# A change to a kernel

A Trainium2 kernel in raw Bass. Each change is traced through the code before it is run; then its result is given, and at the end why.

## The inputs

The reference program's inputs, by name, type and shape:

~~~text
x: float32 [32, 100, 256]
ctx_1024: float32 [32, 361, 256]
L0_attn_Wq_down: float32 [256, 1024]
L0_attn_Wk_down: float32 [256, 1024]
L0_attn_Wv_down: float32 [256, 1024]
L0_attn_Wq_up_c: float32 [64, 8]
L0_attn_Wq_up_e: float32 [64, 8]
L0_attn_Wk_up_c: float32 [64, 8]
L0_attn_Wk_up_e: float32 [64, 8]
L0_attn_Wv_up: float32 [64, 16]
L0_attn_Wc: float32 [256, 256]
L0_xattn_Wq: float32 [256, 256]
L0_xattn_bq: float32 [256]
L0_xattn_Wk: float32 [256, 256]
L0_xattn_bk: float32 [256]
L0_xattn_Wv: float32 [256, 256]
L0_xattn_bv: float32 [256]
L0_xattn_Wo: float32 [256, 256]
L0_xattn_bo: float32 [256]
L0_ffn_gate_w: float32 [64, 256]
L0_ffn_gate_b: float32 [64]
L0_ffn_w1: float32 [64, 176, 256]
L0_ffn_w2: float32 [64, 256, 176]
L0_ffn_w3: float32 [64, 176, 256]
L0_ffn_ws1: float32 [352, 256]
L0_ffn_ws2: float32 [256, 352]
L0_ffn_ws3: float32 [352, 256]
L1_attn_Wq: float32 [256, 256]
L1_attn_bq: float32 [256]
L1_attn_Wk: float32 [256, 256]
L1_attn_bk: float32 [256]
L1_attn_Wv: float32 [256, 256]
L1_attn_bv: float32 [256]
L1_attn_Wo: float32 [256, 256]
L1_attn_bo: float32 [256]
L1_xattn_Wqkv: float32 [768, 256]
L1_xattn_Wout: float32 [256, 256]
L1_xattn_b_out: float32 [256]
L1_xattn_Wgate: float32 [256, 256]
L1_xattn_b_gate: float32 [256]
L1_xattn_gamma: float32 [256]
L1_xattn_beta: float32 [256]
L1_ffn_norm1_w: float32 [256]
L1_ffn_w1: float32 [1024, 256]
L1_ffn_act_scale: float32 [1]
L1_ffn_act_bias: float32 [1]
L1_ffn_norm2_w: float32 [1024]
L1_ffn_w2: float32 [256, 1024]
~~~

## The kernel

This version passes the check below. Parts that the changes do not touch are left out, as marked.

~~~python
from contextlib import ExitStack
import numpy as np
import concourse.bass as bass
from concourse import mybir
F32 = mybir.dt.float32
F32R = mybir.dt.float32r
BF16 = mybir.dt.bfloat16
U32 = mybir.dt.uint32
ALU = mybir.AluOpType
ACT = mybir.ActivationFunctionType
AXIS_X = mybir.AxisListType.X
T = 100
D = 256
P = 128
KC = D // P
# ... lines 16 to 20 left out
LN_EPS = 1e-5
# ... lines 22 to 26 left out
    def before(i, u, j=0, steps=1):
# ... lines 28 to 37 left out
        self.eng, self.sem, self.i, self.per_iter, self.k = eng, sem, i, per_iter, 0
# ... lines 39 to 41 left out
    def wait(self, back=0):
# ... lines 43 to 51 left out
    def sb(self, name, shape, dt=F32):
        return self.ctx.enter_context(self.nc.sbuf_tensor(f"{self.stage}_{name}", shape, dt))
    def ps(self, name, shape, dt=F32):
        return self.ctx.enter_context(self.nc.psum_tensor(f"{self.stage}_{name}", shape, dt))
    def sem(self, name):
        self.semaphores.append(self.nc.alloc_semaphore(f"{self.stage}_{name}"))
        return self.semaphores[-1]
# ... lines 59 to 156 left out
class Norm:
# ... lines 158 to 163 left out
        self.mv = s.sb(tag + "mv", [rows, lots, 2])
        self.spare = s.sb(tag + "spare", [rows, 1])
        self.var = s.sb(tag + "var", [rows, lots])
        self.rstd = s.sb(tag + "rstd", [rows, lots])
        self.power = s.sb(tag + "power", [rows, lots])
        self.var_ready = s.sem(tag + "var_ready")
        self.rstd_ready = s.sem(tag + "rstd_ready")
        self.power_set = s.sem(tag + "power_set")
# ... lines 172 to 177 left out
    def steps_of(self, dve, links, i, sources, outs, out_ready):
        nc, mv = self.nc, self.mv
# ... lines 180 to 193 left out
def self_attention(nc, NB, x_in, x_out, w, later_weights):
    G = GROUPS
    E2 = DH // 2
    EXP_SCALE = float(DH) ** -0.5
    with ExitStack() as ctx:
# ... lines 199 to 237 left out
        const_ready, power_set = s.sem("const_ready"), s.sem("power_set")
# ... lines 239 to 242 left out
        qk_done, roped, copied, summed = (s.sem(n) for n in ("qk_done", "roped", "copied", "summed"))
        kq_turned, kqT_ready = s.sem("kq_turned"), s.sem("kqT_ready")
        scored, max_ready = s.sem("scored"), s.sem("max_ready")
# ... lines 246 to 255 left out
        with nc.Block() as block:
# ... lines 257 to 445 left out
            def _(act):
# ... lines 447 to 476 left out
                def exponential(b):
                    act.wait_ge(shifted, at(b, 1, 1))
                    act.wait_ge(av_done, at(later(b, -1), 1, 1))
                    nc.scalar.activation(prob[:].rearrange("p (h a) -> p h a", h=HPG), A[:T, :, 0:G * T], ACT.Exp,
                                         scale=EXP_SCALE).then_inc(exp_ready, 1)
# ... lines 482 to 547 left out
            def _(dve):
# ... lines 549 to 581 left out
                def add_residual(b):
# ... lines 583 to 594 left out
                    nc.vector.tensor_scalar(o_var[:], o_mv[:, 1:2], LN_EPS, None, ALU.add).then_inc(o_var_ready, 1)
                def finish(b):
# ... lines 597 to 599 left out
                    nc.vector.tensor_scalar(x_o[:, k, :], r[:], o_mv[:, 0:1], o_rstd[:], ALU.subtract, ALU.mult).then_inc(out_ready, 1)
# ... lines 601 to 612 left out
def cross_attention_strided(nc, NB, x_in, x_out, w, src_len, slot_rows, contrib, held):
# ... lines 614 to 623 left out
    with held.ctx:
# ... lines 625 to 651 left out
        mv = s.sb("mv", [T, 2, 2])
        var = s.sb("var", [T, 1])
        rstd = s.sb("rstd", [T, 2, 1])
        power = s.sb("power", [T, 1])
        ln_eps = s.sb("ln_eps", [T, 1])
# ... lines 657 to 659 left out
        S = s.ps("S", [P, LANES, 512])
# ... lines 661 to 663 left out
        zero_set, const_ready, power_set = (s.sem(n) for n in ("zero_set", "const_ready", "power_set"))
# ... lines 665 to 669 left out
        scored, first_max, max_ready, less_ready, prob_ready = (s.sem(n) for n in ("scored", "first_max", "max_ready", "less_ready", "prob_ready"))
        p_turned, pT_ready, av_done, rec_ready, y_ready = (s.sem(n) for n in ("p_turned", "pT_ready", "av_done", "rec_ready", "y_ready"))
        y_turned, yT_ready, o_done, xbo_ready, r_ready = (s.sem(n) for n in ("y_turned", "yT_ready", "o_done", "xbo_ready", "r_ready"))
        stats_ready, mv_ready, var_ready, rstd_ready, out_ready = (s.sem(n) for n in ("stats_ready", "mv_ready", "var_ready", "rstd_ready", "out_ready"))
# ... lines 674 to 684 left out
        with nc.Block() as block:
# ... lines 686 to 731 left out
            def _(pe):
# ... lines 733 to 737 left out
                def turn_rows(b):
                    k = b[1] % 2
                    pe.wait_ge(x_loaded[k], loads_of(b, 1))
# ... lines 741 to 746 left out
                def keys(b, g):
                    k = b[1] % 2
                    if g == 0:
                        pe.wait_ge(ctx_loaded[k], loads_of(b, 1))
# ... lines 751 to 842 left out
            def _(act):
# ... lines 844 to 847 left out
                def exponentials(b):
                    k = b[1] % 2
                    act.wait_ge(less_ready, at(b, 1, 1))
                    nc.scalar.activation(prob[:, k, :, 0:KPH - 1], prob[:, k, :, 0:KPH - 1], ACT.Exp, scale=SC)
                    nc.scalar.activation(prob[:, k, 0, KPH - 1:KPH], prob[:, k, 0, KPH - 1:KPH], ACT.Exp, scale=SC).then_inc(prob_ready, 1)
                def keys_out(b):
                    act.wait_ge(k_done, at(b, KC, 1))
                    act.wait_ge(scored, at(later(b, -1), 1, 1))
                    nc.scalar.activation(kT[:, 0].rearrange("p h s -> p (h s)"), K0[:, 0:NH * KPH], ACT.Identity, bias=bk[:, 0:1]).then_inc(k0_ready, 1)
                def y_out(b):
                    act.wait_ge(y_turned, at(b, 1, 1))
                    act.wait_ge(o_done, at(later(b, -1), 1, 1))
                    for g in range(KC):
                        last = nc.scalar.activation(yT[:, g, :], S[:, 2, g * T:(g + 1) * T], ACT.Identity, bias=bv[:, g:g + 1])
# ... lines 862 to 867 left out
                def queries_out(b):
                    act.wait_ge(q_done, at(b, 1, 1))
                    act.wait_ge(scored, at(later(b, -1), 1, 1))
                    for g in range(KC):
                        last = nc.scalar.activation(qT[:, g, :], QV[:, g * T:(g + 1) * T], ACT.Identity, bias=bq[:, g:g + 1])
# ... lines 873 to 895 left out
            def _(pool):
                for sem in (xbo_ready, rstd_ready):
                    pool.sem_inc(sem, LEAD)
                nc.gpsimd.memset(zero[:], 0.0).then_inc(zero_set, 1)
                nc.gpsimd.memset(ln_eps[:], LN_EPS)
                nc.gpsimd.memset(power[:], -0.5).then_inc(power_set, 1)
                nc.gpsimd.memset(prob[:], 0.0).then_inc(const_ready, 1)
                pool.wait_ge(power_set, 1)
                pool.wait_ge(w_in, W_ALL)
                def add_bias(b):
                    k = b[1] % 2
                    pool.wait_ge(res_loaded[k], loads_of(b, 1))
                    pool.wait_ge(r_ready, at(later(b, -2), 1, 1))
                    nc.gpsimd.tensor_tensor(x_bo[:, k, :], x_res[:, k, :], bo[:], ALU.add).then_inc(xbo_ready, 1)
                def root(b):
                    k = b[1] % 2
                    pool.wait_ge(var_ready, at(b, 1, 1))
                    pool.wait_ge(out_ready, at(later(b, -2), 1, 1))
                    nc.gpsimd.tensor_tensor(rstd[:, k, :], var[:], power[:], ALU.pow).then_inc(rstd_ready, 1)
# ... lines 915 to 921 left out
            def _(dve):
                for sem in (k1_ready, first_max, max_ready, less_ready, pT_ready, rec_ready, y_ready, r_ready, stats_ready, mv_ready, var_ready,
# ... lines 924 to 926 left out
                dve.wait_ge(power_set, 1)
                dve.wait_ge(w_in, W_ALL)
                def maxima(b):
# ... lines 930 to 933 left out
                    nc.vector.tensor_tensor(smax[:, 0, 0:1], smax[:, 0, 0:1], S[:T, 0, KPH - 1:KPH], ALU.max).then_inc(max_ready, 1)
                def less(b):
                    k = b[1] % 2
                    dve.wait_ge(max_ready, at(b, 1, 1))
                    dve.wait_ge(p_turned, at(later(b, -2), 1, 1))
                    nc.vector.tensor_tensor(of_lanes(k, 0, KPH - 1), scores(0, KPH - 1),
                                            smax[:].unsqueeze(3).to_broadcast([T, LANES, KC, KPH - 1]), ALU.subtract)
                    nc.vector.tensor_tensor(prob[:, k, 0, KPH - 1:KPH], S[:T, 0, KPH - 1:KPH], smax[:, 0, 0:1], ALU.subtract).then_inc(less_ready, 1)
# ... lines 942 to 949 left out
                def finish(b):
                    k = b[1] % 2
                    dve.wait_ge(rstd_ready, at(b, 1, 1))
                    dve.wait_ge(stored[k], 16 * (b[1] // 2) + 16 + b[0] * 16)
                    nc.vector.tensor_scalar(x_o[:, k, :], r[:, k, :], mv[:, k, 0:1], rstd[:, k, :], ALU.subtract, ALU.mult).then_inc(out_ready, 1)
# ... lines 955 to 960 left out
                def moments(b):
                    k = b[1] % 2
                    dve.wait_ge(r_ready, at(b, 1, 1))
                    dve.wait_ge(mv_ready, at(b, 1, 0))
                    nc.vector.bn_stats(stats[:], r[:, k, :]).then_inc(stats_ready, 1)
                    dve.wait_ge(stats_ready, at(b, 1, 1))
                    dve.wait_ge(out_ready, at(later(b, -2), 1, 1))
                    nc.vector.memset(spare[:], 0.0)
                    nc.vector.bn_aggr(mv[:, k, :], stats[:]).then_inc(mv_ready, 1)
                    dve.wait_ge(mv_ready, at(b, 1, 1))
                    dve.wait_ge(rstd_ready, at(b, 1, 0))
                    nc.vector.tensor_tensor(var[:], mv[:, k, 1:2], ln_eps[:], ALU.add).then_inc(var_ready, 1)
# ... lines 973 to 1007 left out
def route(nc, NB, x_in, w, slot_rows, xz, held, ffn):
    NT = NB * T // P
    M = FS // HC
    with held.ctx:
# ... lines 1012 to 1057 left out
        hot_ready, chosen_ready, counted, th_ready, h1_ready, hT_ready = (s.sem(n) for n in (
            "hot_ready", "chosen_ready", "counted", "th_ready", "h1_ready", "hT_ready"))
# ... lines 1060 to 1072 left out
        with nc.Block() as block:
            @block.sync
            def _(sp):
# ... lines 1076 to 1079 left out
                def again(b):
                    k = b[1] % 2
                    sp.wait_ge(scattered[k], loads_of(later(b, -2), TOPK))
# ... lines 1083 to 1102 left out
            def _(pe):
# ... lines 1104 to 1108 left out
                def turn_rows(b):
                    k = b[1] % 2
                    pe.wait_ge(x_loaded[k], loads_of(b, 1))
# ... lines 1112 to 1159 left out
            def _(act):
                for sem in (xT_ready, e_ready, th_ready):
# ... lines 1162 to 1167 left out
                def exponentials(b):
# ... lines 1169 to 1172 left out
                    nc.scalar.activation(e[:, k, :], GL[:, 0:EXPERTS], ACT.Exp, bias=nmax[:], accum_out=esum[:]).then_inc(e_ready, 1)
                def gates(b):
# ... lines 1175 to 1177 left out
                    nc.scalar.activation(th[:], H1[k][:HC, :], ACT.Tanh, scale=0.5).then_inc(th_ready, 1)
# ... lines 1179 to 1186 left out
            def _(pool):
                nc.gpsimd.memset(ones[:], 1.0).then_inc(ones_set, 1)
                pool.wait_ge(pad_set, 1)
                def scatter(b):
                    k = b[1] % 2
                    pool.wait_ge(routes_ready, at(b, 1, 1))
                    pool.wait_ge(again_loaded[k], loads_of(b, 2))
# ... lines 1194 to 1204 left out
            def _(dve):
# ... lines 1206 to 1253 left out
                def gate_hidden(b):
                    k = b[1] % 2
                    dve.wait_ge(th_ready, at(b, 1, 1))
# ... lines 1257 to 1289 left out
                def routes(b):
                    k = b[1] % 2
                    dve.wait_ge(slot_w_ready, at(b, 1, 1))
                    dve.wait_ge(scattered[k], loads_of(later(b, -2), TOPK))
# ... lines 1294 to 1296 left out
                def add_rows(b):
                    k = b[1] % 2
                    dve.wait_ge(z_done, at(b, 1, 1))
                    dve.wait_ge(again_loaded[k], loads_of(b, 2))
                    dve.wait_ge(z_stored[k], loads_of(later(b, -2), 1))
# ... lines 1302 to 1337 left out
                def ternary_weights():
# ... lines 1339 to 1352 left out
                    nc.vector.tensor_scalar(w1[:], w1[:], ROUND, 1.0, ALU.subtract, ALU.min).then_inc(ternary, 1)
                    nc.vector.tensor_scalar(w2[:], w2[:], ROUND, 1.0, ALU.subtract, ALU.min).then_inc(ternary, 1)
# ... lines 1355 to 1359 left out
def experts(nc, NB, w, slot_rows, contrib, held):
    with held.ctx:
        s, U = held.s, held.s.U
        done, before = counts(U)
# ... lines 1364 to 1383 left out
        xT_ready, th_ready, y_ready = s.sem("xT_ready"), s.sem("th_ready"), s.sem("y_ready")
# ... lines 1385 to 1387 left out
        with nc.Block() as block:
# ... lines 1389 to 1447 left out
            def _(act):
                for sem in (xT_ready, th_ready, y_ready):
                    act.sem_inc(sem, U)
                def body(i, first):
# ... lines 1452 to 1454 left out
                    for u in range(U):
                        act.wait_ge(up_done, done(i, u))
                        nc.scalar.activation(th[:, u, :], B[u][:, 0:FE], ACT.Tanh, scale=0.5).then_inc(th_ready, 1)
                    for u in range(U):
# ... lines 1459 to 1462 left out
                        nc.scalar.activation(y[:, u, :], B[u][:, 0:D], ACT.Copy, scale=sums[:, u, 0:1]).then_inc(y_ready, 1)
# ... lines 1464 to 1467 left out
            def _(dve):
# ... lines 1469 to 1496 left out
                def body(i, first):
                    read_records(i)
                    for u in range(U):
                        dve.wait_ge(th_ready, done(i, u))
# ... lines 1501 to 1512 left out
def linear_attention(nc, NB, xz, contrib, x_out, held):
    EPS = 1e-6
# ... lines 1515 to 1517 left out
    with held.ctx:
# ... lines 1519 to 1558 left out
        ln_eps = s.sb("ln_eps", [T, 4])
        flow_eps = s.sb("flow_eps", [P, 2 * KC * 2])
        minus = s.sb("minus", [T, 4])
        nmean = s.sb("nmean", [T, 4])
        shift = s.sb("shift", [T, 4])
        stats = s.sb("stats", [T, 4, 6])
        mv = s.sb("mv", [T, 4, 2])
        var = s.sb("var", [T, 4])
        rstd = s.sb("rstd", [T, 4])
# ... lines 1568 to 1570 left out
        ones_set, power_set, half_set = (s.sem(n) for n in ("ones_set", "power_set", "half_set"))
        xz_loaded, rows_loaded, stored = ([s.sem(f"{n}{k}") for k in range(2)] for n in ("xz_loaded", "rows_loaded", "stored"))
        halved, sixth_ready, third_ready, added = (s.sem(n) for n in ("halved", "sixth_ready", "third_ready", "added"))
        stats_ready, mv_ready, var_ready, rstd_ready = (s.sem(n) for n in ("stats_ready", "mv_ready", "var_ready", "rstd_ready"))
        x3_ready, kept, nmean_ready, shift_ready, x_turned, xT_ready = (s.sem(n) for n in ("x3_ready", "kept", "nmean_ready", "shift_ready", "x_turned", "xT_ready"))
        qk_done, th_ready, qk_ready, qke_ready = (s.sem(n) for n in ("qk_done", "th_ready", "qk_ready", "qke_ready"))
# ... lines 1577 to 1593 left out
        with nc.Block() as block:
# ... lines 1595 to 1622 left out
            def _(pool):
                for sem in (nmean_ready, rstd_ready, shift_ready):
# ... lines 1625 to 1629 left out
                nc.gpsimd.memset(ln_eps[:], LN_EPS)
                nc.gpsimd.memset(flow_eps[:], EPS)
                nc.gpsimd.memset(power[:], -0.5).then_inc(power_set, 1)
                pool.wait_ge(power_set, 1)
                def add_halves(b):
                    k = b[1] % 2
                    pool.wait_ge(rows_loaded[k], loads_of(b, 1))
                    nc.gpsimd.tensor_tensor(rows[:, k, :, 0:3, :], rows[:, k, :, 0:3, :], rows[:, k, :, 3:6, :], ALU.add).then_inc(halved, 1)
                def add_rows(b):
                    k = b[1] % 2
                    pool.wait_ge(halved, at(b, 1, 1))
                    pool.wait_ge(xz_loaded[k], loads_of(b, 1))
# ... lines 1642 to 1646 left out
                def roots(b, has):
                    four = slice(0 if has(2) else 2, 4 if has(-3) else 2)
                    pool.wait_ge(var_ready, at(b, 1, 1))
                    pool.wait_ge(shift_ready, at(later(b, -1), 1, 1))
                    nc.gpsimd.tensor_tensor(nmean[:, four], mv[:, four, 0], minus[:, four], ALU.mult).then_inc(nmean_ready, 1)
# ... lines 1652 to 1655 left out
                    nc.gpsimd.tensor_tensor(rstd[:, four], var[:, four], power[:, four], ALU.pow).then_inc(rstd_ready, 1)
                    pool.wait_ge(nmean_ready, at(b, 1, 1))
                    pool.wait_ge(rstd_ready, at(b, 1, 1))
                    nc.gpsimd.tensor_tensor(shift[:, four], nmean[:, four], rstd[:, four], ALU.mult).then_inc(shift_ready, 1)
# ... lines 1660 to 1667 left out
            def _(pe):
                for sem, per in ((x_turned, 1), (qk_done, KC), (v_done, 1), (qk_turned, 2), (den_done, 1), (ab_done, 1), (cons_done, 1),
                                 (esummed, 1), (kv_done, 1), (attended, 1), (y_turned, 1), (o_done, 1)):
                    pe.sem_inc(sem, per * LEAD)
# ... lines 1672 to 1682 left out
                def project(b, j):
                    half = j // 2
                    if j == 0:
                        pe.wait_ge(xT_ready, at(b, 1, 1))
                        pe.wait_ge(th_ready, at(later(b, -1), 2 * KC, 2 * KC))
# ... lines 1688 to 1772 left out
                def project_out(b):
                    pe.wait_ge(yT_ready, at(b, 1, 1))
                    pe.wait_ge(r_ready, at(later(b, -1), 1, 1))
                    if b[1] + 2 < NU:
                        pe.wait_ge(th_ready, at(later(b, 2), 2 * KC, 2 * KC))
# ... lines 1778 to 1815 left out
            def _(act):
                for sem, per in ((x3_ready, 1), (xT_ready, 1), (th_ready, 2 * KC), (qk_ready, 1), (qke_ready, 1), (tok_ready, 2), (ecs_ready, 1),
                                 (yT_ready, 1), (out_ready, 1), (alloc_ready, 1), (raised, 1)):
                    act.sem_inc(sem, per * LEAD)
                act.wait_ge(half_set, 1)
                def normalise(b):
                    k = b[1] % 2
                    act.wait_ge(shift_ready, at(later(b, -2), 1, 1))
                    act.wait_ge(x_turned, at(later(b, -2), 1, 1))
                    act.wait_ge(kept, at(later(b, -2), 1, 1))
                    for two in range(2):
                        last = nc.scalar.activation(x_3[:, k, two, :], acc[:, k, two, :], ACT.Identity, scale=rstd[:, two:two + 1],
                                                    bias=shift[:, two:two + 1])
                    last.then_inc(x3_ready, 1)
                def finish(b):
                    k = b[1] % 2
                    act.wait_ge(shift_ready, at(later(b, 3), 1, 1))
                    act.wait_ge(stored[k], 16 * (b[1] // 2) + 16 + b[0] * 16)
                    for two in range(2):
                        last = nc.scalar.activation(x_o[:, k, two, :], r[:, k, two, :], ACT.Identity, scale=rstd[:, 2 + two:3 + two],
                                                    bias=shift[:, 2 + two:3 + two])
# ... lines 1837 to 1841 left out
                def gates(b):
                    act.wait_ge(qk_ready, at(later(b, -1), 1, 1))
                    act.wait_ge(qke_ready, at(later(b, -1), 1, 1))
                    for j in range(2 * KC):
                        if j % 2 == 0:
                            act.wait_ge(qk_done, at(b, KC, j // 2 + 1))
                        nc.scalar.activation(th[:, j, :], X[1 + j // 2][:, (j % 2) * W2T:(j % 2 + 1) * W2T], ACT.Tanh,
                                             scale=0.5, bias=b_half[:, j:j + 1]).then_inc(th_ready, 1)
                def gates_e(b):
                    k = b[1] % 2
                    act.wait_ge(th_ready, at(b, 2 * KC, 2 * KC))
                    act.wait_ge(cons_done, at(later(b, -2), 1, 1))
                    act.wait_ge(attended, at(later(b, -2), 1, 1))
                    nc.scalar.activation(qk[:, k].rearrange("p j t -> p (j t)"), th[:].rearrange("p j t -> p (j t)"), ACT.Copy,
                                         scale=0.5, bias=0.5).then_inc(qk_ready, 1)
                    nc.scalar.activation(qke[:, k].rearrange("p j t -> p (j t)"), th[:].rearrange("p j t -> p (j t)"), ACT.Copy,
                                         scale=0.5, bias=0.5 + EPS).then_inc(qke_ready, 1)
# ... lines 1859 to 1865 left out
                def allocate(b):
# ... lines 1867 to 1869 left out
                    nc.scalar.activation(alloc[:], sink, ACT.Tanh, scale=0.5).then_inc(alloc_ready, 1)
                    act.wait_ge(comp_ready, at(later(b, -1), 1, 1))
                    nc.scalar.activation(wide(ecs[:]), wide(clipped[:]), ACT.Exp).then_inc(ecs_ready, 1)
                def raise_allocation(b):
                    act.wait_ge(alloc_ready, at(b, 1, 1))
                    nc.scalar.activation(wide(alloc[:]), wide(alloc[:]), ACT.Copy, bias=1.0).then_inc(raised, 1)
# ... lines 1876 to 1879 left out
                def body(b, has):
# ... lines 1881 to 1894 left out
                    if has(2):
                        normalise(later(b, 2))
# ... lines 1897 to 1900 left out
            def _(dve):
                for sem, per in ((kept, 1), (v_ready, 1), (summed, 1), (sums_ready, 1), (wt1_ready, 1),
                                 (inv_ready, 1), (wt2_ready, 1), (clip_ready, 1), (rec_ready, 1), (comp_ready, 1), (vc_ready, 1),
                                 (kv_ready, 1), (g_ready, 1), (y_ready, 1), (r_ready, 1)):
                    dve.sem_inc(sem, per * LEAD)
                for sem, per in ((stats_ready, 1), (mv_ready, 1), (var_ready, 1)):
                    dve.sem_inc(sem, per * (LEAD - 2))
                def moments(b, has):
# ... lines 1909 to 1916 left out
                    dve.wait_ge(shift_ready, at(later(b, -1), 1, 1))
                    for n, src in lots:
                        last = nc.vector.bn_stats(stats[:, n, :], src)
                    last.then_inc(stats_ready, 1)
                    dve.wait_ge(stats_ready, at(b, 1, 1))
                    nc.vector.memset(spare[:], 0.0)
                    for n, src in lots:
                        last = nc.vector.bn_aggr(mv[:, n, :], stats[:, n, :])
                    last.then_inc(mv_ready, 1)
                    dve.wait_ge(mv_ready, at(b, 1, 1))
                    four = slice(lots[0][0], lots[-1][0] + 1)
                    nc.vector.tensor_tensor(var[:, four], mv[:, four, 1], ln_eps[:, four], ALU.add).then_inc(var_ready, 1)
# ... lines 1929 to 2031 left out
                def begin(b, has):
                    if b[1] == FIRST:
                        dve.wait_ge(power_set, 1)
# ... lines 2035 to 2041 left out
def cross_attention(nc, NB, x_in, x_out, w, src_len, held):
    NCH = 3
    STEP = (src_len - 1) // NCH
    ROWS = STEP + 1
    assert STEP * NCH + 1 == src_len and ROWS <= P
    G = GROUPS
    LOTS = NCH + 1
    WIDE = src_len + ROWS
    H2 = DH // 2
    EXP_SCALE = float(DH) ** -0.5
    with held.ctx:
# ... lines 2053 to 2069 left out
        rows_t = s.sb("rows_t", [ROWS, 2, LOTS, D])
        rows_n = s.sb("rows_n", [ROWS, 2, LOTS, D])
        rows_T = s.sb("rows_T", [P, 2, KC, WIDE])
        k_c = s.sb("k_c", [ROWS, LOTS, D])
        k_s = s.sb("k_s", [ROWS, LOTS, D])
        kq = s.sb("kq", [ROWS, 2, LOTS, HEADS, 32])
        kqT = s.sb("kqT", [P, 2, G, WIDE])
        q2T = s.sb("q2T", [P, G, T])
        v1 = s.sb("v1", [ROWS, 2, NCH, HEADS, 32])
        prob = s.sb("prob", [ROWS, NCH, HEADS * T])
# ... lines 2080 to 2086 left out
        dg = s.sb("dg", [T, 2 * D])
        th = s.sb("th", [T, D])
        dif = s.sb("dif", [T, D])
        r = s.sb("r", [T, D])
        x_o = s.sb("x_o", [T, 2, D])
        stats = s.sb("stats", [ROWS, LOTS, 6])
# ... lines 2093 to 2098 stand in the diff
        o_var = s.sb("o_var", [T, 1])
        o_rstd = s.sb("o_rstd", [T, 1])
        spare = s.sb("spare", [T, 1])
        A = s.ps("A", [P, 4, 512])
        C = [s.ps(f"C{k}", [P, 512]) for k in range(3)]
        CA = s.ps("CA", [P, 512])
        w_in = held.w_in
        padded, v_set, cleared, power_set = (s.sem(n) for n in ("padded", "v_set", "cleared", "power_set"))
        fused, fused_sb, wide_ready = s.sem("fused_in_psum"), s.sem("fused_in_sbuf"), s.sem("wide_ready")
# ... lines 2108 to 2114 stand in the diff
        scored, max_ready = s.sem("scored"), s.sem("max_ready")
        q2_turned, q2_ready = s.sem("q2_turned"), s.sem("q2_ready")
        shifted, exp_ready = s.sem("shifted"), s.sem("exp_ready")
        biased, last_biased = s.sem("biased"), s.sem("last_biased")
        v_done, v_ready = s.sem("v_done"), s.sem("v_ready")
        av_done, oT_ready = s.sem("av_done"), s.sem("oT_ready")
        y_turned, rec_ready, y_ready = s.sem("y_turned"), s.sem("rec_ready"), s.sem("y_ready")
        yT_turned, yT_ready, o_done = s.sem("yT_turned"), s.sem("yT_ready"), s.sem("o_done")
        less_ready, dg_ready, th_ready, dif_ready, r_ready = (s.sem(n) for n in ("less_ready", "dg_ready", "th_ready", "dif_ready", "r_ready"))
# ... lines 2124 to 2129 left out
        with nc.Block() as block:
            @block.sync
            def _(sp):
# ... lines 2133 to 2135 left out
                def rows(b):
                    k = b[1] % 2
                    sp.wait_ge(normed, at(b, 1, -1))
                    n_ = b[0] * 2 + b[1]
                    sp.dma_start(rows_t[0:T, k, NCH, :], x_in[n_]).then_inc(loaded[k], 16)
                    for c in range(NCH):
                        sp.dma_start(rows_t[:, k, c, :], w["ctx"][n_, c * STEP:c * STEP + ROWS, :]).then_inc(loaded[k], 16)
# ... lines 2143 to 2163 left out
            def _(pe):
                for sem, per in ((turned, KC), (projected, 2), (kq_turned, G), (scored, G), (q2_turned, 1), (shifted, NCH), (v_done, 2),
                                 (av_done, NCH), (y_turned, 1), (yT_turned, 1), (o_done, 1)):
                    pe.sem_inc(sem, per * LEAD)
# ... lines 2168 to 2176 left out
                def turn_rows(b):
                    k = b[1] % 2
                    pe.wait_ge(normed, at(b, 1, 1))
                    for c in range(KC):
# ... lines 2181 to 2184 left out
                        for n in range(LOTS):
                            o = n * STEP if n < NCH else src_len
                            last = nc.tensor.transpose(C[1 + c][:, o:o + ROWS], rows_n[:, k, n, c * P:(c + 1) * P], ident[:ROWS, :ROWS])
                        last.then_inc(turned, 1)
                def project(bank, o, b, n, wm):
                    k = b[1] % 2
                    a = n * STEP if n < NCH else src_len
                    for c in range(KC):
                        last = nc.tensor.matmul(bank[:ROWS, o:o + D], rows_T[:, k, c, a:a + ROWS], wm[:, c, :], start=(c == 0), stop=(c == KC - 1))
# ... lines 2194 to 2204 left out
                def values_first(b, keys_between):
                    if keys_between:
                        pe.wait_ge(roped, at(later(b, 1), 2, 1))
# ... lines 2208 to 2211 left out
                def values_last(b, keys_between):
                    if keys_between:
                        pe.wait_ge(roped, at(later(b, 1), 2, 2))
# ... lines 2215 to 2217 left out
                def turn_kq(b, j):
# ... lines 2219 to 2226 left out
                    for n in range(LOTS):
                        o = n * STEP if n < NCH else src_len
                        last = nc.tensor.transpose(C[j % 2][:, o:o + ROWS], kq[:, k, n, 4 * j:4 * j + 4, :].rearrange("p h d -> p (h d)"),
                                                   ident[:ROWS, :ROWS])
                    last.then_inc(kq_turned, 1)
                def score(b, j, turned_between):
                    k = b[1] % 2
                    pe.wait_ge(kqT_ready, at(b, G, j + 1))
                    if j == 0:
                        pe.wait_ge(max_ready, at(later(b, -1), G, G))
                    elif turned_between:
                        pe.wait_ge(exp_ready, at(later(b, -1), NCH, j))
                    else:
                        pe.wait_ge(max_ready, at(b, G, j))
# ... lines 2241 to 2245 left out
                def turn_queries(b, keys_between):
                    k = b[1] % 2
                    pe.wait_ge(max_ready, at(b, G, G))
# ... lines 2249 to 2256 left out
                def score_turned(b, n, scores_between):
# ... lines 2258 to 2260 left out
                    if scores_between:
                        pe.wait_ge(max_ready, at(later(b, 1), G, n + 1))
                    else:
                        pe.wait_ge(exp_ready, at(b, NCH, n))
                    for j in range(G):
                        for h in range(HPG):
                            rows = slice(32 * h, 32 * h + DH + 1)
                            last = nc.tensor.matmul(A[:ROWS, h, j * T:(j + 1) * T], kqT[rows, k, j, n * STEP:n * STEP + ROWS], q2T[rows, j, :],
                                                    start=True, stop=True)
                    last.then_inc(shifted, 1)
                def attend(b, n):
# ... lines 2272 to 2274 left out
                    else:
                        pe.wait_ge(last_biased, at(b, 1, 1))
# ... lines 2277 to 2279 left out
                    rows = ROWS if n == NCH - 1 else STEP
# ... lines 2281 to 2345 left out
                    if has(0):
                        attend(b, 1)
                    if has(2):
                        for j in range(1, G):
                            turn_kq(later(b, 2), j)
                periods(pe, NB, FIRST, LAST, REACH, body)
# ... lines 2352 to 2358 stand in the diff
                act.wait_ge(v_set, 1)
                def queries_out(b):
                    act.wait_ge(q2_turned, at(b, 1, 1))
                    act.wait_ge(shifted, at(later(b, -1), NCH, NCH))
                    nc.scalar.activation(q2T[:].rearrange("p g t -> p (g t)"), C[0][:, 0:G * T], ACT.Copy).then_inc(q2_ready, 1)
                def rows_out(b):
                    k = b[1] % 2
                    act.wait_ge(v_done, at(later(b, -2), 2, 2))
                    for c in range(KC):
                        act.wait_ge(turned, at(b, KC, c + 1))
                        nc.scalar.activation(rows_T[:, k, c, :], C[1 + c][:, 0:WIDE], ACT.Identity,
                                             scale=gamma[:, c:c + 1], bias=beta[:, c:c + 1]).then_inc(rowsT_ready, 1)
                def attended_out(b):
# ... lines 2372 to 2377 stand in the diff
                    nc.scalar.activation(prob[:, n, :].rearrange("p (h a) -> p h a", h=HPG), A[:ROWS, :, 0:G * T], ACT.Exp,
                                         scale=EXP_SCALE).then_inc(exp_ready, 1)
                def values_first(b):
                    k = b[1] % 2
                    act.wait_ge(v_done, at(b, 2, 1))
                    act.wait_ge(av_done, at(later(b, -2), NCH, NCH))
                    nc.scalar.activation(v1[:, k, 0:2, :, 0:DH].rearrange("p n h d -> p (n h) d"),
                                         C[0][:ROWS, :].rearrange("p (a d) -> p a d", d=DH), ACT.Copy).then_inc(v_ready, 1)
                def values_last(b):
                    k = b[1] % 2
                    act.wait_ge(v_done, at(b, 2, 2))
                    nc.scalar.activation(v1[:, k, 2, :, 0:DH], C[1][:ROWS, 0:D].rearrange("p (a d) -> p a d", d=DH), ACT.Copy).then_inc(v_ready, 1)
# ... lines 2390 to 2393 left out
                def gate(b):
                    act.wait_ge(dg_ready, at(b, 1, 1))
                    act.wait_ge(dif_ready, at(later(b, -1), 1, 1))
                    nc.scalar.activation(th[:], dg[:, D:2 * D], ACT.Tanh, scale=0.5).then_inc(th_ready, 1)
# ... lines 2398 to 2402 left out
                def body(b, has):
# ... lines 2404 to 2408 left out
                        attended_out(later(b, -1))
                    if has(0):
                        exponential(b, 0)
                        exponential(b, 1)
                    if has(1):
# ... lines 2414 to 2419 stand in the diff
                        values_last(later(b, 1))
                    if has(2):
                        kq_out(later(b, 2), 0)
                    if has(-1):
                        gate(later(b, -1))
# ... lines 2425 to 2435 stand in the diff
                pool.wait_ge(cleared, 2)
                def apply_bias(b, n):
                    pool.wait_ge(exp_ready, at(b, NCH, n + 1))
                    chunk = prob[:, n, :].rearrange("p (h t) -> p h t", t=T)
                    nc.gpsimd.tensor_tensor(chunk, chunk, exp_bias[:, n, :].unsqueeze(1).to_broadcast([ROWS, HEADS, T]),
                                            ALU.mult).then_inc(biased, 1)
                def finish_rope(b):
                    k = b[1] % 2
                    pool.wait_ge(roped, at(b, 2, 2))
# ... lines 2445 to 2449 left out
                    nc.gpsimd.tensor_tensor(out[:, :, 0:H2], plain[:, :, 0, :], cross[:, :, 1, :], ALU.subtract)
                    nc.gpsimd.tensor_tensor(out[:, :, H2:DH], plain[:, :, 1, :], cross[:, :, 0, :], ALU.add).then_inc(summed, 1)
                def raise_power(b):
                    pool.wait_ge(var_ready, at(b, 1, 1))
                    pool.wait_ge(normed, at(later(b, -1), 1, 1))
                    nc.gpsimd.tensor_tensor(rstd[:], var[:], power[:], ALU.pow).then_inc(rstd_ready, 1)
# ... lines 2456 to 2459 left out
                def residual(b):
                    k = b[1] % 2
                    pool.wait_ge(res_loaded[k], loads_of(b, 1))
                    pool.wait_ge(r_ready, at(later(b, -2), 1, 1))
                    nc.gpsimd.tensor_tensor(less[:, k, 0:D], bo[:], x_res[:, k, :], ALU.subtract)
# ... lines 2465 to 2474 left out
                    if has(0):
                        apply_bias(b, 1)
                        residual(b)
                raise_power((0, 0))
                pool.wait_ge(w_in, W_ALL)
# ... lines 2480 to 2486 stand in the diff
                nc.vector.memset(rows_t[:, :, NCH, :], 0.0).then_inc(padded, 1)
                dve.wait_ge(w_in, W_ALL)
                nc.vector.tensor_copy(bo_wide[:], bo_col[:].unsqueeze(2).to_broadcast([P, KC, T])).then_inc(wide_ready, 1)
                nc.vector.memset(kq[:], 0.0).then_inc(cleared, 1)
                dve.wait_ge(cleared, 1)
# ... lines 2492 to 2498 left out
                def moments(b):
                    k = b[1] % 2
                    dve.wait_ge(loaded[k], loads_of(b, LOTS))
                    for n in range(LOTS):
                        last = nc.vector.bn_stats(stats[:, n, :], rows_t[:, k, n, :])
                    last.then_inc(stats_ready, 1)
                    dve.wait_ge(stats_ready, at(b, 1, 1))
                    nc.vector.memset(spare[:], 0.0)
                    for n in range(LOTS):
                        last = nc.vector.bn_aggr(mv[:, n, :], stats[:, n, :])
# ... lines 2509 to 2523 stand in the diff
                        dve.wait_ge(summed, at(later(b, -1), 1, 1))
                    two = slice(2 * half, 2 * half + 2)
                    src = C[half][:ROWS, :].rearrange("p (n a d) -> p n a d", n=2, d=H2)
                    for dst, table in ((k_c, cos), (k_s, sin)):
                        last = nc.vector.tensor_tensor(dst[:, two, :].rearrange("p n (a d) -> p n a d", d=H2), src,
                                                       table[:, two, :].unsqueeze(2).to_broadcast([ROWS, 2, 2 * HEADS, H2]), ALU.mult)
                    last.then_inc(roped, 1)
                def maxima(b, j):
# ... lines 2532 to 2535 left out
                    nc.vector.tensor_reduce(kq[:T, k, NCH, 4 * j:4 * j + 4, DH:DH + 1].rearrange("p h o -> p (h o)"), A[:T, :, 0:src_len],
                                            axis=AXIS_X, op=ALU.max).then_inc(max_ready, 1)
                def apply_bias(b):
# ... lines 2539 to 2541 left out
                    nc.vector.tensor_tensor(chunk, chunk, exp_bias[:, n, :].unsqueeze(1).to_broadcast([ROWS, HEADS, T]),
                                            ALU.mult).then_inc(last_biased, 1)
# ... lines 2544 to 2551 left out
                def differ(b):
# ... lines 2553 to 2555 left out
                    dve.wait_ge(th_ready, at(later(b, -1), 1, 1))
                    dve.wait_ge(dif_ready, at(later(b, -1), 1, 1))
                    nc.vector.tensor_tensor(dg[:], C[2][:T, :], less[:, k, :], ALU.add).then_inc(dg_ready, 1)
                def mix(b):
                    k = b[1] % 2
                    dve.wait_ge(th_ready, at(b, 1, 1))
# ... lines 2562 to 2571 left out
                    nc.vector.tensor_scalar(o_var[:], o_mv[:, 1:2], LN_EPS, None, ALU.add).then_inc(o_var_ready, 1)
                def finish(b):
# ... lines 2574 to 2576 left out
                    nc.vector.tensor_scalar(x_o[:, k, :], r[:], o_mv[:, 0:1], o_rstd[:], ALU.subtract, ALU.mult).then_inc(out_ready, 1)
                def body(b, has):
# ... lines 2579 to 2588 left out
                    if has(2):
                        rope(later(b, 2), 1)
                    if has(3):
                        moments(later(b, 3))
                    if has(-2):
                        finish(later(b, -2))
# ... lines 2595 to 2601 stand in the diff
                        maxima(later(b, 1), 3)
# ... lines 2603 to 2609 stand in the diff
    F = 1024
    FC = F // P
    EPS_N, EPS_Q = 1e-8, 1e-5
    NT = NB * T // P
    assert NT * P == NB * T
    with held.ctx:
# ... lines 2616 to 2656 left out
        power_set, const_ready = s.sem("power_set"), s.sem("const_ready")
# ... lines 2658 to 2673 left out
        with nc.Block() as block:
# ... lines 2675 to 2702 left out
            def _(pool):
# ... lines 2704 to 2708 left out
                nc.gpsimd.memset(eps[:, 2:3], LN_EPS).then_inc(power_set, 1)
                pool.wait_ge(power_set, 1)
# ... lines 2711 to 2794 left out
            def _(act):
                for sem in (x_squared, relu_done, h_squared, h_summed, h_ready, xiT_ready, hiT_ready):
                    act.sem_inc(sem, LEAD)
                def square_x(b, slot):
                    k = b[1] % 2
                    act.wait_ge(x_loaded[k], loads_of(b, 1))
                    act.wait_ge(x_squared, at(b, 1, 0))
                    nc.scalar.activation(sq_x[:], x_t[:, k, :], ACT.Square, scale=1.0 / D ** 0.5,
# ... lines 2803 to 2807 left out
                def relu(b, slot):
# ... lines 2809 to 2812 left out
                    nc.scalar.activation(h[:, k, :], H[k][:], ACT.Relu, scale=backw[:, slot, 1:2]).then_inc(relu_done, 1)
# ... lines 2814 to 2817 left out
                def sum_h(b, slot):
# ... lines 2819 to 2821 left out
                    nc.scalar.activation(sq_h[:], h[:, k, :], ACT.Square, scale=a_root[:, 0:1], bias=a_root[:, 1:2],
                                         accum_out=ss[:, slot, 0:1]).then_inc(h_summed, 1)
                def scale_h(b):
                    k = b[1] % 2
                    act.wait_ge(h_summed, at(b, 1, 1))
                    nc.scalar.activation(h[:, k, :], h[:, k, :], ACT.Identity, scale=a_s[:, 0:1], bias=a_s[:, 1:2]).then_inc(h_ready, 1)
# ... lines 2828 to 2850 left out
            def _(dve):
# ... lines 2852 to 2863 left out
                def norm_x(b, slot):
                    k = b[1] % 2
                    dve.wait_ge(x_loaded[k], loads_of(b, 1))
# ... lines 2867 to 2885 left out
                def finish(b):
# ... lines 2887 to 2889 left out
                    nc.vector.tensor_scalar(x_o[:, k, :], r[:], o_mv[:, 0:1], o_rstd[:], ALU.subtract, ALU.mult).then_inc(out_ready, 1)
# ... lines 2891 to 2896 left out
                def whole_h(b):
                    dve.wait_ge(h_scaled, at(b, 1, 1))
                    dve.wait_ge(h_turned, at(b, 1, 0))
                    nc.vector.tensor_scalar(hi[:], hn[:], ROUND, 127.0, ALU.subtract, ALU.min).then_inc(hi_ready, 1)
                def whole_x(b):
                    dve.wait_ge(x_scaled, at(b, 1, 1))
                    dve.wait_ge(x_turned, at(b, 1, 0))
                    nc.vector.tensor_scalar(xi[:], xn[:], ROUND, 127.0, ALU.subtract, ALU.min).then_inc(xi_ready, 1)
                def residual(b, slot):
                    k = b[1] % 2
                    dve.wait_ge(y_done, at(b, 1, 1))
                    dve.wait_ge(res_loaded[k], loads_of(b, 1))
# ... lines 2909 to 2946 left out
def at(b, per, nth):
    i, off = b
    return i * (2 * per) + ((off + LEAD) * per + nth)
def later(b, d):
    return (b[0], b[1] + d)
def loads_of(b, dmas):
    i, off = b
    return i * (16 * dmas) + 16 * dmas * (off // 2 + 1)
def periods(eng, NB, first, last, reach, body, lo=2):
# ... lines 2956 to 3000 left out
def position_bias(lq, lkv, length=128):
    pos = np.arange(length, dtype=np.float32)
    dist = np.abs(pos[None, :] - pos[:, None])
    bias = (np.exp(-dist * np.float32(0.1)) - dist * np.float32(0.05)).astype(np.float64)
    return (resize_matrix(length, lq).T.astype(np.float64) @ bias @ resize_matrix(length, lkv).astype(np.float64)).astype(np.float32)
def shape_constants(src_len, batch):
# ... lines 3007 to 3017 left out
    bias = position_bias(T, src_len)
    c["exp_bias_xa"] = np.exp(np.stack([bias[:, a:a + step + 1].T for a in first[:3]], 1).astype(np.float64)).astype(np.float32)
# ... lines 3020 to 3085 left out
~~~

## The check

Each version is built for the chip and then run in the instruction-level simulator with its race detector on. The run must end, and the outputs must be finite and agree with the reference within bounds. A version can fail by a data race, a semaphore race, a deadlock, NaN or inf, wrong values, a read of memory that it has not written, or a refusal by the build. The simulator fills memory that was never written with NaN and refuses most reads of bytes that still belong to an earlier tile.

## Change 1, to the kernel above

~~~diff
--- before.py
+++ after.py
@@ -2093,6 +2093,10 @@
         mv = s.sb("mv", [ROWS, LOTS, 2])
         var = s.sb("var", [ROWS, LOTS])
         rstd = s.sb("rstd", [ROWS, LOTS])
+        nmean = s.sb("nmean", [ROWS, LOTS])
+        shift = s.sb("shift", [ROWS, LOTS])
+        nothing = s.sb("nothing", [ROWS, LOTS])
+        ln_eps = s.sb("ln_eps", [ROWS, LOTS])
         power = s.sb("power", [ROWS, LOTS])
         o_stats = s.sb("o_stats", [T, 6])
         o_mv = s.sb("o_mv", [T, 2])
@@ -2108,7 +2112,8 @@
         loaded = [s.sem(f"loaded{k}") for k in range(2)]
         res_loaded = [s.sem(f"res_loaded{k}") for k in range(2)]
         stored = [s.sem(f"stored{k}") for k in range(2)]
-        stats_ready, mv_ready, var_ready, rstd_ready, normed = (s.sem(n) for n in ("stats_ready", "mv_ready", "var_ready", "rstd_ready", "normed"))
+        stats_ready, mv_ready, var_ready, rstd_ready, shift_ready, normed = (s.sem(n) for n in (
+            "stats_ready", "mv_ready", "var_ready", "rstd_ready", "shift_ready", "normed"))
         turned, rowsT_ready = s.sem("turned"), s.sem("rowsT_ready")
         projected, roped, summed = s.sem("projected"), s.sem("roped"), s.sem("summed")
         kq_turned, kqT_ready = s.sem("kq_turned"), s.sem("kqT_ready")
@@ -2352,7 +2357,7 @@
             @block.scalar
             def _(act):
                 for sem, per in ((rowsT_ready, KC), (kqT_ready, G), (q2_ready, 1), (exp_ready, NCH), (v_ready, 2), (oT_ready, 1), (yT_ready, 1),
-                                 (th_ready, 1)):
+                                 (th_ready, 1), (normed, 1)):
                     act.sem_inc(sem, per * LEAD)
                 act.wait_ge(w_in, W_ALL)
                 act.wait_ge(cleared, 2)
@@ -2372,6 +2377,15 @@
                     act.wait_ge(av_done, at(b, NCH, NCH))
                     act.wait_ge(y_turned, at(later(b, -1), 1, 1))
                     nc.scalar.activation(oT[:].rearrange("p g t -> p (g t)"), CA[:, 0:G * T], ACT.Copy).then_inc(oT_ready, 1)
+                def normalise(b):
+                    k = b[1] % 2
+                    act.wait_ge(loaded[k], loads_of(b, LOTS))
+                    act.wait_ge(shift_ready, at(b, 1, 1))
+                    act.wait_ge(turned, at(later(b, -2), KC, KC))
+                    for n in range(LOTS):
+                        last = nc.scalar.activation(rows_n[:, k, n, :], rows_t[:, k, n, :], ACT.Identity, scale=rstd[:, n:n + 1],
+                                                    bias=shift[:, n:n + 1])
+                    last.then_inc(normed, 1)
                 def exponential(b, n):
                     act.wait_ge(shifted, at(b, NCH, n + 1))
                     act.wait_ge(av_done, at(later(b, -1), NCH, n + 1))
@@ -2414,6 +2428,8 @@
                         values_first(later(b, 1))
                     if has(-1):
                         y_out(later(b, -1))
+                    if has(3):
+                        normalise(later(b, 3))
                     if has(0):
                         exponential(b, 2)
                     if has(1):
@@ -2425,11 +2441,14 @@
                     if has(2):
                         for j in range(1, G):
                             kq_out(later(b, 2), j)
+                normalise((0, 0))
                 periods(act, NB, FIRST, LAST, REACH, body)
             @block.gpsimd
             def _(pool):
                 for sem, per in ((rstd_ready, 1), (summed, 1), (biased, NCH - 1), (less_ready, 1), (o_rstd_ready, 1)):
                     pool.sem_inc(sem, per * LEAD)
+                nc.gpsimd.memset(nothing[:], 0.0)
+                nc.gpsimd.memset(ln_eps[:], LN_EPS)
                 nc.gpsimd.memset(power[:], -0.5).then_inc(power_set, 1)
                 nc.gpsimd.memset(v1[:], 1.0).then_inc(v_set, 1)
                 pool.wait_ge(power_set, 1)
@@ -2480,7 +2499,7 @@
                 periods(pool, NB, FIRST, LAST, REACH, body)
             @block.vector
             def _(dve):
-                for sem, per in ((stats_ready, 1), (mv_ready, 1), (var_ready, 1), (normed, 1), (roped, 2), (max_ready, G), (last_biased, 1),
+                for sem, per in ((stats_ready, 1), (mv_ready, 1), (var_ready, 1), (shift_ready, 1), (roped, 2), (max_ready, G), (last_biased, 1),
                                  (rec_ready, 1), (y_ready, 1), (dg_ready, 1), (dif_ready, 1), (r_ready, 1), (o_stats_ready, 1),
                                  (o_mv_ready, 1), (o_var_ready, 1), (out_ready, 1)):
                     dve.sem_inc(sem, per * LEAD)
@@ -2509,15 +2528,13 @@
                     last.then_inc(mv_ready, 1)
                     dve.wait_ge(mv_ready, at(b, 1, 1))
                     dve.wait_ge(rstd_ready, at(later(b, -1), 1, 1))
-                    nc.vector.tensor_scalar(var[:], mv[:, :, 1], LN_EPS, None, ALU.add).then_inc(var_ready, 1)
-                def normalise(b):
-                    k = b[1] % 2
+                    dve.wait_ge(shift_ready, at(later(b, -1), 1, 1))
+                    nc.vector.tensor_tensor(var[:], mv[:, :, 1], ln_eps[:], ALU.add)
+                    nc.vector.tensor_tensor(nmean[:], nothing[:], mv[:, :, 0], ALU.subtract).then_inc(var_ready, 1)
+                def centre(b):
                     dve.wait_ge(rstd_ready, at(b, 1, 1))
-                    dve.wait_ge(turned, at(later(b, -2), KC, KC))
-                    for n in range(LOTS):
-                        last = nc.vector.tensor_scalar(rows_n[:, k, n, :], rows_t[:, k, n, :], mv[:, n, 0:1], rstd[:, n:n + 1],
-                                                       ALU.subtract, ALU.mult)
-                    last.then_inc(normed, 1)
+                    dve.wait_ge(normed, at(later(b, -1), 1, 1))
+                    nc.vector.tensor_tensor(shift[:], nmean[:], rstd[:], ALU.mult).then_inc(shift_ready, 1)
                 def rope(b, half):
                     dve.wait_ge(projected, at(b, 2, half + 1))
                     if half == 0:
@@ -2595,7 +2612,7 @@
                     if has(1):
                         maxima(later(b, 1), 2)
                     if has(3):
-                        normalise(later(b, 3))
+                        centre(later(b, 3))
                     if has(-1):
                         differ(later(b, -1))
                     if has(1):
@@ -2603,7 +2620,7 @@
                     if has(0):
                         apply_bias(b)
                 moments((0, 0))
-                normalise((0, 0))
+                centre((0, 0))
                 periods(dve, NB, FIRST, LAST, REACH, body)
 ROUND = 12582912.0
 def bit_ffn(nc, NB, x_in, x_out, held):
~~~

### Trace

1. Hunks in order.
   - SBUF: adds `nmean`, `shift`, `nothing`, `ln_eps`, each `[ROWS, LOTS]`.
   - Semaphores: adds `shift_ready`.
   - ACT prologue: takes over the `normed` lead.
   - ACT: new `normalise(b)` reads `rows_t`, `rstd`, `shift` and writes `rows_n`.
   - ACT body: `normalise(later(b, 3))` sits between `y_out(b-1)` and `exponential(b, 2)`; `normalise((0, 0))` runs before the periods.
   - Pool prologue: memsets of `nothing` and `ln_eps` before that of `power`.
   - DVE prologue: the lead of `normed` becomes that of `shift_ready`.
   - DVE `moments`: computes `var` with `ln_eps` and `nmean` with `nothing`.
   - DVE: `centre` replaces `normalise`, in the body and in the prologue.

2. Shapes and space. LOTS is 4, so each new tensor has 16 bytes of data per partition. That growth is small and the full total cannot be formed. `mv[:, :, 1]` and `ln_eps[:]` are both `[ROWS, 4]`. ACT takes `rstd[:, n:n+1]` as scale and `shift[:, n:n+1]` as bias, both `[ROWS, 1]`. All operands are in SBUF, legal for DVE, ACT and Pool.

3. Arithmetic. The old value is (x - m) * rstd. The new one is x * rstd + shift, with shift = (0 - m) * rstd. These agree up to rounding. Padding rows of lot NCH are zero, so their mean is 0 and variance plus eps is positive, and the power stays finite.

4. Removed waits. DVE `normalise` carried `rstd_ready` at b and `turned` at b-2. The first moves to `centre`, the second to ACT `normalise`. `rows_n[:, k]` is therefore not overwritten before PE has transposed slot k of unit b-2.

5. Do `rstd` and `shift` survive until ACT has read them? Pool's `raise_power(b)` has `pool.wait_ge(normed, at(later(b, -1), 1, 1))`, and `normed` now comes from the last ACT instruction reading `rstd`. `centre(b)` has the same wait before writing `shift`. For unit 0 both need LEAD, met by `act.sem_inc`; for unit 1 both need LEAD + 1, the real `normalise((0, 0))`. Both reuses are ordered.

6. Is `nmean` safe? `moments(b)` writes it after `shift_ready` at b-1, which `centre(b-1)` increments after reading it. `var_ready` hangs on the later `nmean` instruction, after `var` in the same strict FIFO. The Trainium skill warns that FIFO alone does not make a same-engine read-after-write safe. `centre(b)` reads `nmean` only after `rstd_ready` at b, which Pool raises after waiting for `var_ready` at b. That semaphore chain closes the question.

7. `rows_t` reuse. SP `rows(b)` waits for `at(b, 1, -1)` on `normed`: LEAD - 1 for unit 0, LEAD + 1 for unit 2, which is completion of unit 0's ACT reads. The bn_stats reads precede that through `mv_ready`, `var_ready`, `rstd_ready` and `shift_ready`. ACT's own wait on `loaded[k]` is `loads_of(b, LOTS)`: 64 for unit 0, 128 for unit 2. The next loads into the slot cannot start before `normed`, so no foreign increment fills this count.

8. Does the new position on ACT close a cycle? In a middle period b, ACT waits for `shift_ready` of b+3 before `exponential(b, 2)`. On DVE `centre(b+3)` follows `maxima(b+1, 2)`. Score j=2 with turned queries between waits for `exp_ready` at `at(b, NCH, 2)`, the second exponential, already issued before `normalise`. `exponential(b, 2)` waits for `shifted` 3, and `score_turned(b, 2)` needs `max_ready` 3 of b+1, so that exponential already came after `maxima(b+1, 2)`. `centre(b+3)` also needs `normed` of b+2, from the preceding ACT period, and `raise_power(b+3)`, whose printed waits are on `var_ready` of b+3 and that same `normed`. The printed lines show no cycle. PE and Pool bodies are partly left out, so their full order cannot be checked.

9. Prologue and last trip. ACT `normalise((0, 0))` follows `w_in`, `cleared` 2 and `v_set`; none of those printed producers waits for `normed`. DVE `moments((0, 0))` then `centre((0, 0))` feed it, with Pool `raise_power((0, 0))` between. At the tail, the DVE and ACT calls are both under `has(3)`, so increments and waits end with the same unit.

10. Who writes `ln_eps` and `nothing` before DVE's first read? Pool: `nc.gpsimd.memset(nothing[:], 0.0)`, `nc.gpsimd.memset(ln_eps[:], LN_EPS)`, then the memset of `power` with `.then_inc(power_set, 1)`. The reader is DVE in `moments((0, 0))`. DVE's printed prologue waits for `w_in` and for `cleared` 1, its own kq memset. Neither comes from these Pool memsets.

11. Do the waits inside `moments((0, 0))` give the edge?
   - `loaded[0]` at 64 comes from SP DMAs, gated by `normed` at LEAD - 1, which ACT's lead increments meet.
   - `stats_ready` and `mv_ready` are DVE's own.
   - `rstd_ready` at `at((0, -1), 1, 1)` is LEAD. Pool raises it with `pool.sem_inc(sem, per * LEAD)`, placed before the memsets, so it proves nothing about them.
   - `shift_ready` at LEAD comes from DVE's lead.

   The only real Pool increment of `rstd_ready` for unit 0 follows `var_ready`, hence follows the reads in question.

12. Could another path supply it? `pool.wait_ge(power_set, 1)` orders Pool only. `act.wait_ge(v_set, 1)` orders ACT, after the memsets, but no printed DVE wait before `moments((0, 0))` rests on an ACT instruction after that point. `cross_attention_strided` and `linear_attention` read a Pool-written `ln_eps` on DVE too, and both print `dve.wait_ge(power_set, 1)`. Here the old code passed `LN_EPS` as an immediate and needed none. Seven DVE lines before `moments` are left out, unchanged by the diff; the printed lines contain no such wait.

13. Weighing. The buffer handovers `rstd`, `shift`, `nmean`, `rows_t` and `rows_n` close, as does the printed part of the deadlock question. What stays open is DVE's first read of `ln_eps` and `nothing` against Pool's memsets, with nothing printed ordering them. The row loads probably take long enough for the memsets to land, so stale or NaN bytes are unlikely, but the race detector judges by ordering. The forecast is a data race on the new constants; the omitted prologue lines are the remaining doubt.

Verdict before the run: it fails with a data race (chance of passing: 27 in 100).

### Result

The version failed with a data race.

~~~text
RaceCondition: Single-core race (core 0)
READ(xa_ln_eps) without proper synchronization with prior op WRITE(xa_ln_eps) which is Pool instruction #519, but this READ is only synchronized with Pool instructions through #517.
Prior Instruction I-10422 :  PL Memset out=[dt.float32@xa_ln_eps_set:[[4, 121], [1, 4]]] mode=Const constant=925353388 
Current Instruction I-10674 : DVE TensorTensor wait:S[xa_shift_ready]>=4 out=[dt.float32@xa_var_set:[[4, 121], [1, 4]]] in=[dt.float32@xa_mv_set+1:[[8, 121], [2, 4]], dt.float32@xa_ln_eps_set:[[4, 121], [1, 4]]] op=AluOpType.add 
~~~

## Trying a fix

Steps 10 to 12 found it: DVE's `var` add, I-10674, reads `ln_eps` synchronized only through Pool #517, before memset #519, I-10422. `nothing` has the same gap. DVE needs `power_set`, raised by the `power` memset after both, before `moments((0, 0))`.

~~~diff
--- before.py
+++ after.py
@@ -2620,4 +2620,5 @@
                     if has(0):
                         apply_bias(b)
+                dve.wait_ge(power_set, 1)
                 moments((0, 0))
                 centre((0, 0))
~~~

The wait puts both constant memsets before every DVE read of them, as `linear_attention` and `cross_attention_strided` already do. `power_set` is raised in Pool's prologue with no printed wait before it, so a deadlock is unlikely, and neither a count nor the space total changes. The remaining risk is a second race hidden behind this one, in the handover of `normalise` to ACT; steps 5 to 7 make that unlikely. Chance of passing: 87 in 100.

The patched version passed the check.

The pass confirms that the race on `ln_eps` is gone and that no second fault, deadlock included, shows in the checked run; the patched version was not run on a chip. The patch cures the fault and keeps the whole change. It gives up only the freedom of the first `moments` to start before the memset of `power` is done. No run reported a race on `nothing` by itself.

## Why change 1 failed

The deciding rule is on the Trainium skill's page on the architecture: engines run independently, and only semaphores order them. A wait on the completion of a later Pool memset covers the earlier ones too, since by the skill's GPSIMD page an instruction completes only when all eight cores are done, and each core takes its shares in turn. Before the change the constant was an immediate, so DVE read nothing that Pool had filled for it. A chip has the same hazard; not run.

The trace in hindsight. The verdict was right, by the real cause. Steps 10 and 11 decided it, and they hold. The counts recomputed from the code, with LEAD = 4 from the wait for `shift_ready` in the message, agree: 64 and 128 for the loads, and LEAD - 1 = 3 and LEAD + 1 = 5 for `normed`.

Steps 12 and 13 left a doubt over the omitted DVE lines; the message settles it. Step 8 left part of the PE and Pool order open; the pass of the patched version shows no deadlock in the checked run. Step 13's remark on timing stays not run.

To carry over. When an immediate becomes a tensor filled by another engine's compute instruction, find a wait on the reading engine, before its first read, whose increment comes, directly or through a chain of waits on other engines, from the completion of that fill or of a later compute instruction or explicit drain of the filling engine. A lead increment issued before the fill does not count.
